# A change to a kernel

A Trainium2 kernel in Tile. Each change is traced through the code before it is run; then its result is given, and at the end why.

## The inputs

From the reference program:

~~~python
kernel_name = 'mk_adaln_ffn_d4_seqx_r4_0d8495'
~~~

The reference program's inputs, by name, type and shape:

~~~text
x: float32 [2, 1024, 256]
cond_1024: float32 [2, 256]
mask_SxS_bk0: bool [1024, 1024]
L0_cond_weight: float32 [256, 256]
L0_ffn_gate_w: float32 [256, 32]
L0_ffn_shared_gate_w: float32 [256, 512]
L0_ffn_shared_up_w: float32 [256, 512]
L0_ffn_shared_down_w: float32 [512, 256]
L0_ffn_routed_gate_w: float32 [32, 256, 512]
L0_ffn_routed_up_w: float32 [32, 256, 512]
L0_ffn_routed_down_w: float32 [32, 512, 256]
L1_cond_Wq: float32 [256, 256]
L1_cond_Wk: float32 [256, 256]
L1_cond_Wv: float32 [256, 256]
L1_cond_Wt: float32 [256, 256]
L1_cond_Wo: float32 [256, 256]
L1_ffn_sim_matrix: float32 [256, 16]
L1_ffn_gates: float32 [16]
L1_ffn_q_proj: float32 [16, 256, 128]
L1_ffn_k_proj: float32 [16, 256, 128]
L1_ffn_v_proj: float32 [16, 256, 128]
L1_ffn_o_proj: float32 [16, 128, 256]
L2_cond_W_router: float32 [8, 512]
L2_cond_router_bias: float32 [8]
L2_cond_s_w1: float32 [2, 512, 256]
L2_cond_s_w3: float32 [2, 512, 256]
L2_cond_s_w2: float32 [2, 256, 512]
L2_cond_r_w1: float32 [8, 256, 256]
L2_cond_r_w2: float32 [8, 256, 256]
L2_ffn_gate_W: float32 [8, 256]
L2_ffn_w1_e: float32 [8, 256, 1024]
L2_ffn_w3_e: float32 [8, 256, 1024]
L2_ffn_w2_e: float32 [8, 1024, 256]
L2_ffn_w1_s: float32 [8, 256, 128]
L2_ffn_w3_s: float32 [8, 256, 128]
L2_ffn_w2_s: float32 [8, 128, 256]
L3_cond_router_W: float32 [512, 8]
L3_cond_router_bias: float32 [8]
L3_cond_w1: float32 [256, 512]
L3_cond_w3: float32 [256, 512]
L3_cond_w2: float32 [512, 256]
L3_cond_W1e: float32 [8, 256, 256]
L3_cond_W2e: float32 [8, 256, 256]
L3_ffn_Wg: float32 [256, 16]
L3_ffn_W1: float32 [16, 256, 512]
L3_ffn_b1: float32 [16, 512]
L3_ffn_W2: float32 [16, 512, 256]
L3_ffn_b2: float32 [16, 256]
~~~

## The kernel

This version passes the check below. Parts that the changes do not touch are left out, as marked.

~~~python
from contextlib import ExitStack
from itertools import chain
import concourse.bass as bass
import concourse.tile as tile
from concourse import mybir
from concourse._compat import with_exitstack
from concourse.masks import make_identity
F32 = mybir.dt.float32
I32 = mybir.dt.int32
U32 = mybir.dt.uint32
U8 = mybir.dt.uint8
BF16 = mybir.dt.bfloat16
AF = mybir.ActivationFunctionType
ALU = mybir.AluOpType
AX = mybir.AxisListType
PSUM = bass.MemoryType.PSUM
DRAM = bass.MemoryType.DRAM
P = 128
D = 256
DR = D + 2
S = 1024
N = 2048
NT = N // P
# ... lines 24 to 29 stand in the diff
class Ctx:
    pass
class Ring:
    def __init__(self, t, n):
        self.t, self.n, self.i, self.held = t, n, 0, set()
    def take(self, m=1, hold=None):
        while self.i + m > self.n or self.held & set(range(self.i, self.i + m)):
            self.i = self.i + 1 if self.i + m < self.n else 0
        i, self.i = self.i, self.i + m
        if hold is not None:
            self.held |= set(range(i, i + m))
            hold += range(i, i + m)
        return self.t[:, i * 1024:(i + m) * 1024]
# ... lines 43 to 45 left out
class Sets:
    def __init__(self, t):
        self.t, self.c = t, {}
    def tile(self, shape, dtype, name, tag):
        i = self.c.get(tag, 0)
        self.c[tag] = i + 1
        j = 2 * ("ew1", "ew3", "ew2").index(tag) + i % 2
        ap = self.t[:, j * 2048:(j + 1) * 2048]
        if dtype != F32:
            ap = ap.bitcast(dtype)
        if len(shape) == 3:
            ap = ap.rearrange("p (a b) -> p a b", b=shape[2])
        return ap
# ... lines 59 to 65 stand in the diff
    make_identity(nc, k.ident)
    k.ones = cp.tile([P, P], F32, name="ones")
    nc.vector.memset(k.ones, 1.0)
    k.before = cp.tile([P, P], F32, name="before")
    nc.gpsimd.affine_select(out=k.before, in_=k.ones, compare_op=ALU.is_ge, fill=0.0,
                            base=-1, pattern=[[1, P]], channel_multiplier=-1)
# ... lines 72 to 76 left out
    nc.gpsimd.affine_select(out=k.hm, in_=k.ones[:, 0:8], compare_op=ALU.is_ge, fill=0.0,
                            base=0, pattern=[[-16, 8]], channel_multiplier=1)
    nc.gpsimd.affine_select(out=k.hm, in_=k.hm, compare_op=ALU.is_ge, fill=0.0,
                            base=15, pattern=[[16, 8]], channel_multiplier=-1)
    ii = k.zero.bitcast(I32)[:, 0:CAP]
    nc.gpsimd.iota(ii, pattern=[[1, CAP]], base=0, channel_multiplier=0)
    k.iota = cp.tile([P, CAP], F32, name="iota")
# ... lines 84 to 87 left out
    nc.gpsimd.iota(it, pattern=[[P, NT]], base=0, channel_multiplier=1)
    k.tok = cp.tile([P, NT], F32, name="tok")
# ... lines 90 to 131 left out
    ixf = pool.tile([P, NT, 8], F32, name=name + "_ixf", tag="ixf")
# ... lines 133 to 138 left out
def _one_hot(k, pool, ixf, n, E, name, tag=None):
    oh = pool.tile([P, NT, E], F32, name=name, tag=tag or name)
# ... lines 141 to 150 left out
def _route(k, pool, psum, M, cum, E, T, nslots, nsets, name):
# ... lines 152 to 159 left out
    cs = pool.tile([P, E], F32, name=name + "_cs", tag="r_cs")
# ... lines 161 to 168 left out
    end = pool.tile([P, E], F32, name=name + "_end", tag="r_end")
    nc.vector.tensor_tensor_scan(end, k.ones[:, 0:E], nt, 0.0, ALU.mult, ALU.add)
    base = pool.tile([P, E], F32, name=name + "_base", tag="r_base")
    nc.vector.tensor_sub(base, end, nt)
    nc.vector.tensor_scalar_mul(base, base, float(T))
    pos = pool.tile([P, NT, E], F32, name=name + "_pos", tag="r_pos")
# ... lines 175 to 178 left out
    of = pool.tile([P, nslots], F32, name=name + "_of", tag="r_of")
# ... lines 180 to 190 left out
    nc.vector.tensor_copy(used, end[0:1, E - 1:E])
    return pos, eid, of, used
def _rows_of(k, pool, oh, pos, E, name, tag=None):
    nc = k.nc
    t = pool.tile([P, NT, E], F32, name=name + "_w", tag="rt")
    nc.vector.tensor_mul(t, oh, pos)
    f = pool.tile([P, NT], F32, name=name + "_f", tag="r_f")
    nc.vector.tensor_reduce(f, t, AX.X, ALU.add)
# ... lines 199 to 204 stand in the diff
                                                              mybir.DependencyReason.DATA))
class Rows:
    def __init__(self, k, ap, zero):
        self.k, self.ap, self.n = k, ap, 0
        self.old, self.new, self.read = [], [], [i.ins.name for i in zero]
    def begin(self):
        self.n += 1
        self.old, self.new, self.read = self.read, [], []
    def scatter(self, rows, idx, ref=None, **end):
# ... lines 214 to 217 left out
        k.tc.declare_no_dep(i.ins, group=group, reason="rows of their own")
# ... lines 219 to 223 left out
    def paced(self, rows, idxs):
        todo = [(rows[:, t, :], idx[:, t:t + 1]) for t in range(NT) for idx in idxs]
        return [lambda ref=None, a=a: self.scatter(*a, ref) for a in todo]
    def load(self, dst, src):
        i = self.k.nc.sync.dma_start(dst, src)
        _after(self.k, i, self.new)
        self.read.append(i.ins.name)
        return i
class Lead:
    def __init__(self, k, routing, at, per):
        self.k, self.at, self.per = k, at, per
        self.n, self.sends, self.made, self.late = 0, [], None, max(at)
        self.parts = routing(self)
        while 0 in self.at:
            self.part()
    def part(self):
        self.at = self.at[1:]
        next(self.parts, None)
# ... lines 242 to 247 stand in the diff
                    self.sends.pop(0)()
        elif self.n > self.late:
            for _ in range(min(self.per, len(self.sends))):
                self.sends.pop(0)(mul)
    def finish(self):
        while self.sends:
# ... lines 254 to 261 stand in the diff
    return k.nc.sync.dma_start(dst.rearrange("(p r) d -> p r d", p=P).rearrange("p (m r) d -> p m (r d)", r=n),
                               _bc(src.rearrange("p r d -> p (r d)"), 1, [P, m, n * d]))
def _token_major(k, psum, src, t, ref=None):
    ps = psum.tile([P, 2, P], F32, name="ps_tm", tag="t", bufs=2)
    for c in range(2):
        i = k.nc.tensor.transpose(ps[:, c, :], src[:, c, t * P:(t + 1) * P], k.ident)
        if ref is not None:
            _behind(k, i, ref)
    return ps.rearrange("p c d -> p (c d)")
def _channel_major(k, psum, rows, ref=None, made=None):
    ps = psum.tile([P, 2, P], F32, name="ps_cm", tag="t", bufs=2)
    for c in range(2):
        i = k.nc.tensor.transpose(ps[:, c, :], rows[:, c * P:(c + 1) * P], k.ident)
        if ref is not None:
            _behind(k, i, ref)
        if made is not None:
            made.append(i)
    return ps
# ... lines 280 to 282 left out
        ps = psum.tile([E, 4, P], F32, name="ps_gt", tag="t", bufs=2)
# ... lines 284 to 287 left out
    ps = psum.tile([P, TB], F32, name="ps_sp", tag="sp", bufs=2)
    k.nc.tensor.matmul(ps, k.sel[0:E, e, :], GT[0:E, tb * TB:(tb + 1) * TB], start=True, stop=True)
    return ps
def _layer0(k):
    nc, A, XT, HT, Xt, Ht = k.nc, k.A, k.XT, k.HT, k.Xt, k.Ht
    E, F, T, NOV = 32, 512, P, 21
    C = 96
    NS = E * C // T
# ... lines 296 to 302 left out
    def weights(src):
        ws = [k.ring.take().rearrange("p (c f) -> p c f", f=f) for f in (F, F, D)]
        for w, n in zip(ws, ("L0_r1", "L0_r3", "L0_r2")):
            sent.append(nc.sync.dma_start(w, A[n][src].rearrange("o (c p) f -> p (o c) f", p=P)))
        return ws
    units = [k.R[:, i * 1024:(i + 1) * 1024] for i in (*range(5, 20), 0, 1)] + \
        [XT[:, c, h * 1024:(h + 1) * 1024] for c in range(2) for h in range(2)] + [HT[:, c, 0:1024] for c in range(2)]
    ws = [[None] * 3 for _ in range(E)]
    kinds = [("L0_r1", F), ("L0_r3", F), ("L0_r2", D)]
    todo = [(e, j) for e in range(E) for j in range(3)]
    def ahead(free, ref=None):
# ... lines 314 to 321 left out
        rp = ctx.enter_context(tc_pool(k, "l0r", 1))
        pool = ctx.enter_context(tc_pool(k, "l0p", 2))
        psum = ctx.enter_context(tc_pool(k, "l0ps", 4, PSUM))
        warm = psum.tile([P, 4, P], F32, name="warm0", tag="mm")
        for _ in range(4):
# ... lines 327 to 334 left out
        hold = []
# ... lines 336 to 367 left out
        def stream(t, mm=None):
# ... lines 369 to 396 left out
        got = []
        shared(0, lead)
        rows, eid, nov, end = got
# ... lines 400 to 402 left out
        slots = Slots(k, pool, psum, ref=sent[-1])
# ... lines 404 to 432 left out
    k.ring.i = 7
# ... lines 434 to 445 left out
        k.ring.held = set(held)
        slots = Slots(k, pool, psum)
# ... lines 448 to 459 left out
        k.ring.i, k.ring.held = free[0], set(free[1])
    def rest(clear=False):
# ... lines 462 to 505 left out
    oh = _one_hot(k, pool, ixf, 0, E, name + "_oh", "s_oh")
# ... lines 507 to 518 left out
    w = pool.tile([P, NT, E], F32, name=name + "_w", tag="rt")
# ... lines 520 to 522 left out
    cs = pool.tile([P, E], F32, name=name + "_cs", tag="s_cs")
# ... lines 524 to 530 left out
    end = pool.tile([P, E], F32, name=name + "_end", tag="s_end")
    nc.vector.tensor_tensor_scan(end, k.ones[:, 0:E], nt, 0.0, ALU.mult, ALU.add)
    base = pool.tile([P, E], F32, name=name + "_base", tag="s_base")
# ... lines 534 to 547 left out
    rows = keep.tile([P, NT], U32, name=name + "_rows", tag="s_rows")
# ... lines 549 to 589 left out
    nc, A = k.nc, k.A
# ... lines 591 to 599 left out
        mm = pool.tile([P, S], U8, name="l1_mm", bufs=2)
# ... lines 601 to 610 left out
    nc.tensor.matmul(pd, k.ones, d1, start=True, stop=True)
# ... lines 612 to 654 left out
        E = 16
# ... lines 656 to 696 left out
    nc, (_, row) = k.nc, _layer1_sums(k)
# ... lines 698 to 702 left out
    nc, XT, Xt = k.nc, k.XT, k.Xt
    E, w = 16, k.w1
# ... lines 705 to 710 left out
        last = i
# ... lines 712 to 714 left out
        for _ in range(n):
# ... lines 716 to 748 left out
            ps = psum.tile([P, TB], F32, name=name, tag="mm")
# ... lines 750 to 781 left out
        at = pool.tile([P, TB], F32, name="s_a")
# ... lines 783 to 862 left out
        hi = _inv_sqrt(nc, pool, hn, [P, 2], "s_hi")
# ... lines 864 to 868 left out
        ixf = pool.tile([P, 2, 8], F32, name="s_ixf")
# ... lines 870 to 938 left out
        col, rows = _layer1_sums(k)
# ... lines 940 to 942 left out
        W1, W3, _ = k.l2
# ... lines 944 to 971 left out
    nc, A, XT, HT = k.nc, k.A, k.XT, k.HT
# ... lines 973 to 1099 left out
    nc, A, XT, HT = k.nc, k.A, k.XT, k.HT
    E = 16
# ... lines 1102 to 1231 left out
def _logits(k, psum, pool, src, w, E, name, dst, func=None, bias=None):
    nc = k.nc
    ps = psum.tile([P, TB], F32, name="ps_lt", tag="mm")
# ... lines 1235 to 1243 left out
        nc.scalar.activation(lt, ps, func, bias=bias)
# ... lines 1245 to 1248 left out
def _behind(k, inst, ref):
    k.tc.add_manual_dep(inst.ins, ref.ins.name,
                        mybir.DependencyInfo(mybir.DependencyClass.NoSync,
                                             mybir.DependencyReason.SCHED_ONLY))
def _warm(k, psum, ref, n, **tile):
    ps = psum.tile([P, TB], F32, name="warm", **(tile or {"tag": "mm"}))
    for _ in range(n):
# ... lines 1256 to 1258 left out
        ref = i
    return ref
def _shared(k, pool, psum, X, tb, W1, W3, W2, nf, hook=None, mid=None):
    nc = k.nc
    cols = slice(tb * TB, (tb + 1) * TB)
    po = [psum.tile([P, 2, D], F32, name="spo%d" % i, tag="o", bufs=2) for i in range(2)]
    mul = None
    def end(f, a, mul, ref):
        for g in range(4):
            mm = nc.tensor.matmul(po[g // 2][:, g % 2, :], a[:, g * P:(g + 1) * P], W2[:, f, :],
                                  start=f == 0 and g % 2 == 0, stop=f == nf - 1,
                                  skip_group_check=True)
            if ref is not None:
                _behind(k, mm, ref)
        if hook:
            hook(f, mul, mm)
# ... lines 1275 to 1278 left out
        for ps, W in ((pg, W1), (pu, W3)):
# ... lines 1280 to 1289 left out
        mul = nc.vector.tensor_mul(a, sg, pu)
# ... lines 1291 to 1295 left out
    cols = slice(0, TB)
    po = [psum.tile([P, 2, D], F32, name="spo%d" % i, tag="o", bufs=2) for i in range(2)]
    todo, last = [], []
# ... lines 1299 to 1301 left out
        for ps, W in ((pg, W1), (pu, W3)):
# ... lines 1303 to 1308 left out
        mul = nc.vector.scalar_tensor_tensor(g, u, bias[:, 2 + n // 4, 0:1], g, ALU.add, ALU.mult)
# ... lines 1310 to 1315 left out
    for n, (f, a, mul) in enumerate(todo):
# ... lines 1317 to 1323 left out
def _back(k, psum, src, dst, t, ref=None):
    ps = psum.tile([P, 2, P], F32, name="ps_bk", tag="t", bufs=2)
# ... lines 1326 to 1331 left out
class Combine:
    def __init__(self, k, pool, psum, rows, dst, dstT, per, lead, nf):
        self.k, self.pool, self.psum, self.rows = k, pool, psum, rows
        self.dst, self.dstT, self.per, self.lead, self.nf = dst, dstT, per, lead, nf
        self.added, self.put = 0, 0
    def add(self, t, ref=None):
# ... lines 1338 to 1343 left out
        self.added = t + 1
# ... lines 1345 to 1355 left out
    def finish(self):
        for t in range(self.added, NT):
            self.add(t)
        for t in range(self.put, NT):
            i = _back(self.k, self.psum, self.dst, self.dstT, t)
        return i
def _name_rows(k, rows, ixf, base):
    k.nc.vector.tensor_scalar_add(rows[:, :, D], k.tok2, float(base))
    k.nc.vector.tensor_copy(rows[:, :, D + 1], ixf[:, :, 0])
class Tokens:
    def __init__(self, k, pool, psum, gate, dst, dstT, nf, next=None):
        self.k, self.pool, self.psum, self.gate = k, pool, psum, gate
        self.dst, self.dstT, self.next = dst, dstT, next
# ... lines 1369 to 1380 stand in the diff
                i = k.nc.vector.tensor_scalar_mul(d, y[:, n, :], g)
            else:
                i = k.nc.vector.scalar_tensor_tensor(d, y[:, n, :], g, d, ALU.mult, ALU.add)
            if ref is not None:
                _behind(k, i, ref)
        self.added = t + 1
    def back(self, t, ref=None):
        _back(self.k, self.psum, self.dst, self.dstT, t, ref)
        self.put = t + 1
    def hook(self, f, mul, mm):
        h, self.h = self.h, self.h + 1
        mul = self.mul = mul or self.mul
# ... lines 1393 to 1399 left out
    def pair(self):
        for t in range(self.added, min(self.added + 2, NT)):
            self.add(t)
        for t in range(self.put, self.added):
            self.back(t)
# ... lines 1405 to 1407 left out
def _slot_weights(k, eid, i, sets, E):
    nc, ns = k.nc, len(sets)
    e = nc.sync.value_load(eid[0:1, i:i + 1], min_val=0, max_val=E)
    new = {} if i < ns else {"cond": e < E}
    e = nc.s_assert_within(e, 0, E - 1, skip_runtime_bounds_check_because="at E the load is skipped")
    for t, a in sets[i % ns]:
        nc.sync.dma_start(t, a[bass.ds(e, 1)].rearrange("o (c p) f -> p (o c) f", p=P), **new)
    return [t for t, _ in sets[i % ns]]
# ... lines 1416 to 1424 stand in the diff
                _behind(self.k, self.load, self.ref)
    def rows(self, i, made=None):
        k, nc, pool = self.k, self.k.nc, self.pool
        self.fetch(i)
# ... lines 1429 to 1435 stand in the diff
            self.dst[i] = pool.tile([P, 1], U32, name="sdst", bufs=5)
            j = nc.vector.scalar_tensor_tensor(self.dst[i], xs[:, D:D + 1], -float(self.base), n,
                                               ALU.add, ALU.add)
# ... lines 1439 to 1451 stand in the diff
        self.turn(lo)
    def stage(self, insts):
        for i in insts:
            if self.last is not None:
                _behind(self.k, i, self.last)
        self.last = insts[-1]
    def fetch(self, i):
        if i < self.hi:
            self.slots.fetch(i)
    def turn(self, i):
        if i < self.hi:
            made = []
# ... lines 1464 to 1470 stand in the diff
        self.close()
        part = next(p)
        while part is not None:
            self.stage(part)
            self.part = part
            part = next(p)
        self.old = i, p
    def close(self):
        if self.old:
            i, p = self.old
            self.stage(next(p))
            self.slots.put(i, next(p))
            self.old = None
# ... lines 1484 to 1503 left out
        a = pool.tile([P, 4 * nh, P], F32, name="fa")
# ... lines 1505 to 1523 left out
class Split:
    def __init__(self, k, pool, psum, slots, F, hi):
        self.k, self.pool, self.psum, self.slots, self.F, self.n = k, pool, psum, slots, F, F // P
        self.hi = hi
        self.xT, self.last, self.old = {}, None, None
# ... lines 1529 to 1532 left out
        self.last = insts[-1]
    def product(self, name, xT, cols, j):
        ps = self.psum.tile([P, self.F], F32, name=name, tag="mm")
# ... lines 1536 to 1539 left out
    def turn(self, a):
        n, nc = self.n, self.k.nc
        pt = self.psum.tile([P, n, P], F32, name="fpt", tag="mm")
        self.stage([nc.tensor.transpose(pt[:, f, :], a[:, f * P:(f + 1) * P], self.k.ident)
                    for f in range(n)])
        aT = self.pool.tile([P, n, P], F32, name="faT", tag="fa")
        nc.vector.tensor_copy(aT[:, 0:n // 2], pt[:, 0:n // 2])
        nc.scalar.copy(aT[:, n // 2:], pt[:, n // 2:])
        return aT
    def end(self, i, aT, cols):
        n, nc = self.n, self.k.nc
        po = self.psum.tile([P, D], F32, name="fpo", tag="o", bufs=2)
        self.stage([nc.tensor.matmul(po[r, :], aT[:, f, r], w[2][:, f, :], start=f == 0,
                                     stop=f == n - 1, skip_group_check=True)
                    for f in range(n) for r, w in cols])
        y = self.pool.tile([P, D], F32, name="ys", bufs=4)
        nc.scalar.copy(y, po)
        self.slots.put(i, y)
    def slot(self, i, cols):
# ... lines 1559 to 1562 left out
        xT = self.xT.pop(i)
# ... lines 1564 to 1568 left out
        a = pool.tile([P, self.F], F32, name="fa", tag="sa")
        mul = nc.vector.tensor_mul(a, sg, pu)
# ... lines 1571 to 1575 left out
    def rows(self, i):
# ... lines 1577 to 1581 left out
        self.xT[i] = self.slots.rows(i, made)
        self.stage(made)
    def finish(self):
        self.end(*self.old)
def _cond_moe(k, name, wr, bias, W1, W3, W2, nf, hold, R1, R2, gate_mult, final, lead, most, next=None):
    nc, A, XT, HT, Xt, Ht = k.nc, k.A, k.XT, k.HT, k.Xt, k.Ht
    rp, pool, psum = k.rp, k.pool, k.psum
# ... lines 1589 to 1597 stand in the diff
        _logits(k, psum, rp, XT, w, E, name, s, AF.Sigmoid, k.small[wr, "b"])
# ... lines 1599 to 1614 stand in the diff
        big = rp.tile([P, NT], F32, name=name + "_big", tag="big")
        nc.vector.tensor_single_scalar(big, den, 1e-9, ALU.is_gt)
# ... lines 1617 to 1619 left out
        nc.vector.tensor_scalar(big, big, -0.5, 0.5, ALU.mult, ALU.add)
        gate = []
        for n in range(2):
            nc.vector.tensor_mul(oh[n], oh[n], s)
            g = rp.tile([P, NT], F32, name=name + "_g%d" % n, tag="g%d" % n)
            nc.vector.tensor_reduce(g, oh[n], AX.X, ALU.add)
            nc.vector.tensor_mul(g, g, den)
            nc.vector.tensor_add(g, g, big)
# ... lines 1628 to 1633 stand in the diff
        else:
            po = _shared(k, pool, psum, XT, tb, W1, W3, W2, nf, hook, mid)
        for i in range(2):
            t = tb * 4 + i * 2
            if added():
                nc.vector.scalar_tensor_tensor(Ht[:, t:t + 2, :], po[i], final, Ht[:, t:t + 2, :],
# ... lines 1640 to 1646 stand in the diff
        lead_.hook(f, mul, mm)
    for tb in range(lead):
# ... lines 1649 to 1657 stand in the diff
    used = nc.values_load(used[0:1, 0:1], min_val=0, max_val=NS)
    slots(0, most)
# ... lines 1660 to 1667 stand in the diff
    c.there = NT
    k.ring.drop(hold)
    if next:
        next.finish(c)
    else:
        c.finish()
def _shared_pieces(k, F, hold):
# ... lines 1675 to 1680 left out
def _shared_weights(k, n1, n3, n2, F, hold):
    ws = _shared_pieces(k, F, hold)
# ... lines 1683 to 1686 left out
def _layer2_ffn(k):
    nc, A, XT, HT, Xt, Ht = k.nc, k.A, k.XT, k.HT, k.Xt, k.Ht
    rp, pool, psum = k.rp, k.pool, k.psum
    E, F, T, NS, base = 8, 1024, P, 39, 4096
    hold = []
    shw = _shared_weights(k, "L2_w1s", "L2_w3s", "L2_w2s", F, hold)
    gw = k.small["L2_gw"]
    sets = []
# ... lines 1695 to 1698 left out
    def routing(lead):
        lg = rp.tile([P, NT, E], F32, name="l2f_lg", tag="lg")
        _logits(k, psum, rp, HT, gw, E, "l2f", lg)
        m8, ixf = _top(nc, rp, lg, E, "l2f")
        _name_rows(k, k.Hr, ixf, base)
        oh = [_one_hot(k, rp, ixf, n, E, "l2f_oh%d" % n, "oh%d" % n) for n in range(2)]
        M = rp.tile([P, NT, E], F32, name="l2f_M", tag="M")
# ... lines 1706 to 1708 left out
        pos, eid, of, used = _route(k, rp, psum, M, cum, E, T, NS, len(sets), "l2f")
        rows = [_rows_of(k, rp, oh[n], pos, E, "l2f_rows%d" % n, "rows%d" % n) for n in range(2)]
        k.x.begin()
        lead.sends = k.x.paced(k.Hr, rows)
# ... lines 1713 to 1718 left out
        gate = []
# ... lines 1720 to 1725 left out
        lead.made = gate, eid, of, used
# ... lines 1727 to 1732 left out
    lead = Lead(k, routing, (2, 4), 2)
    for tb in range(3):
        shared(tb, lead.hook)
    gate, eid, of, used = lead.finish()
    k.t.begin()
    by = Slots(k, pool, psum, of, base)
    def slots(lo, hi):
        series = Series(k, by, lo, hi)
# ... lines 1741 to 1755 left out
    k.l3_hold = []
    k.l3 = _shared_weights(k, "L3_s1", "L3_s3", "L3_s2", 512, k.l3_hold)
    c.finish()
class Last:
    E, F = 16, 512
    K, PARTS = P, 32
    def __init__(self, k):
        self.k, E = k, self.E
# ... lines 1764 to 1772 stand in the diff
        self.val = rp.tile([P, NT], F32, name="l3f_val")
        self.z = rp.tile([P, 4, 2, self.K], BF16, name="l3f_z")
        self.cum = rp.tile([P, NT + 1, E], F32, name="l3f_cum")
        self.acc = rp.tile([P, NT, 7], F32, name="l3f_acc")
        self.ids = rp.tile([P, NT, 2, E], BF16, name="l3f_ids")
# ... lines 1778 to 1790 stand in the diff
        nc.vector.memset(self.acc, 0.0)
        for t in range(NT):
            c = sum((q + 1) * TB - max(t * P, q * TB) for q in range(t // 4, NB) if self.on_act(t))
            c -= P * sum(self.on_act(u) for u in range(4 * (t // 4) + 4) if u <= t)
            nc.gpsimd.memset(self.acc[:, t, 4:5], float(c))
        nc.vector.memset(self.z, 0.0)
        for side, at, v in ((0, self.E, 1.0), (1, self.E, -1.0)):
            nc.vector.memset(self.z[:, :, side, at:at + 1], v)
        for i in range(3):
            nc.vector.memset(self.z[:, :, 0, self.PARTS + 2 * i:self.PARTS + 2 * i + 1], 1.0)
            nc.vector.memset(self.z[:, :, 1, self.PARTS + 2 * i + 1:self.PARTS + 2 * i + 2], -1.0)
# ... lines 1802 to 1808 stand in the diff
    def sides(self, q):
# ... lines 1810 to 1817 stand in the diff
        ts, cols = slice(4 * q, 4 * q + 4), slice(q * TB, (q + 1) * TB)
        got = {}
        def behind(i, ref):
# ... lines 1821 to 1827 stand in the diff
                    i = nc.tensor.matmul(ps[32 * j:32 * j + 32, :], k.small["L3_Wg"][:, c, :],
                                         k.HT[:, c, (4 * q + j) * P:(4 * q + j + 1) * P],
                                         start=c == 0, stop=c == 1, skip_group_check=True)
                    behind(i, mm)
            lt = got["lt"] = pool.tile([P, P], F32, name="l3f_lt")
            nc.scalar.copy(lt, ps)
        def top(mul, mm):
# ... lines 1835 to 1851 left out
        def rows(mul, mm):
            oh, z, v, n = self.oh[:, ts, :], self.z, self.val[:, ts], self.PARTS
# ... lines 1854 to 1882 left out
        def beats(t):
            def unit(mul, mm):
                lo = max(t * P, q * TB)
                own = t >= 4 * q
                n = (q + 1) * TB - lo
                d = psum.tile([P, TB], F32, name="l3f_d", tag="mm")
                left, right = self.sides(t // 4)[0], self.sides(q)[1]
                i = nc.tensor.matmul(d[:, 0:n], left[:, (t % 4) * P:(t % 4 + 1) * P], right[:, TB - n:TB],
                                     start=True, stop=not own, skip_group_check=True)
                behind(i, mm)
# ... lines 1893 to 1899 stand in the diff
                                         accum_out=to)
                else:
                    i = nc.vector.scalar_tensor_tensor(w[:, 0:n], d[:, 0:n], 0.0,
# ... lines 1903 to 1939 stand in the diff
        nc.vector.tensor_reduce(rank, self.acc, AX.X, ALU.add)
        rank16 = k.rp.tile([P, NT], BF16, name="l3f_rank16")
        nc.vector.tensor_scalar_mul(rank16, rank, 0.5)
        ps = k.psum.tile([P, 2, 2, E], F32, name="l3f_pi", tag="t", bufs=2)
        for h in range(2):
            A = k.pool.tile([P, 8, CAP], BF16, name="l3f_A", tag="fa")
            nc.vector.tensor_tensor(A, _bc(k.iota16, 1, [P, 8, CAP]),
                                    _bc(rank16[:, 8 * h:8 * h + 8], 2, [P, 8, CAP]), ALU.is_equal)
# ... lines 1948 to 1953 left out
        self.src, self.dst, _ = self.numbers(ps[:, 0], E, "")
# ... lines 1955 to 1960 left out
        self.ref = _warm(k, k.psum, ref, 10)
        s, d, made = self.numbers(pg, 4, "g")
        self.src, self.dst = ([t[:, i:i + 1] for t, n in ((a, E), (b, 4)) for i in range(n)]
                              for a, b in ((self.src, s), (self.dst, d)))
# ... lines 1965 to 1974 left out
    def numbers(self, ps, n, name):
# ... lines 1976 to 1980 left out
        src = k.rp.tile([P, n], U32, name="l3f_src" + name)
# ... lines 1982 to 1984 left out
        dst = k.rp.tile([P, n], U32, name="l3f_dst" + name)
        return src, dst, nc.vector.tensor_copy(dst, t[2])
    def run(self):
        k, nc, E, F = self.k, self.k.nc, self.E, self.F
        pool, psum, b1 = k.pool, k.psum, k.small["L3_b1"]
        X = k.HT.rearrange("p c n -> p (c n)").rearrange("p (b f) -> p b f", f=2 * D)
        order = [x for i in range(4) for x in (*range(4 * i, 4 * i + 4), E + i)]
        order = order[:-3] + [order[-1]] + order[-3:-1]
        at = {}
        def fetch(n):
            if n < len(order):
                i = order[n]
                at[i] = X[:, (n + 4) % 8, :]
                _gather(k, at[i], k.hx, self.src[i])
# ... lines 1999 to 2005 stand in the diff
            k.tc.declare_no_dep(s.ins, group="out", reason="rows of their own")
            k.tc.add_to_no_dep_group("out", s.ins)
            _after(k, s, self.outs)
        def slot(e, xT):
            W1, W2, _ = self.w[e]
# ... lines 2011 to 2023 left out
        def group(i, xT):
            ws = self.w[4 * i:4 * i + 4]
# ... lines 2026 to 2043 left out
            for f in range(4):
                for g in range(4):
                    nc.tensor.matmul(po[quad[g], :], h[:, f, quad[g]], ws[g][1][:, f, :],
                                     start=f == 0, stop=f == 3, skip_group_check=True)
            return po
        for n in range(5):
# ... lines 2050 to 2056 stand in the diff
                end(i, group(i - E, xT), self.b2g[:, i - E, :])
                for e in range(4 * (i - E), 4 * (i - E) + 4):
                    k.ring.drop(self.w[e][2])
                self.weights()
# ... lines 2061 to 2067 stand in the diff
        return k.tc.tile_pool(name=name, bufs=bufs)
    return k.tc.tile_pool(name=name, bufs=bufs, space=space)
@with_exitstack
def kernel_body(ctx: ExitStack, tc: tile.TileContext, A, out):
    k = Ctx()
    k.tc, k.nc, k.A, k.out = tc, tc.nc, A, out
    nc = k.nc
    k.cp = ctx.enter_context(tc.tile_pool(name="const", bufs=1))
    mp = ctx.enter_context(tc.tile_pool(name="main", bufs=1))
    k.XT = mp.tile([P, 2, N], F32, name="XT")
    k.HT = mp.tile([P, 2, N], F32, name="HT")
    k.acc = mp.tile([P, NT * DR], F32, name="ACC")
    k.ACC = k.acc[:, 0:2 * N].rearrange("p (c s) -> p c s", s=N)
    k.Xr = mp.tile([P, NT, DR], F32, name="Xt")
    k.Xt = k.Xr[:, :, 0:D]
    k.R = mp.tile([P, 20 * 1024], F32, name="ring")
    k.ring = Ring(k.R, 20)
    k.sets = Sets(k.R)
    k.Hr = k.acc.rearrange("p (t d) -> p t d", d=DR)
    k.Ht = k.Hr[:, :, 0:D]
    k.zero = k.Hr[:, NT - 1, :]
    k.zeros = k.Hr[:, NT - 4:, :]
    _consts(k)
    dp = ctx.enter_context(tc.tile_pool(name="rows", bufs=1, space=DRAM))
    k.xbuf = dp.tile([47 * P, DR], F32, name="xbuf")
    k.tbuf = dp.tile([2 * N, D], F32, name="tbuf")
    k.ybuf = dp.tile([47 * P, D], F32, name="ybuf")
    k.hx = dp.tile([N, 2 * D], F32, name="hx")
    with ExitStack() as l1:
        k.pre = l1.enter_context(tc_pool(k, "l1pre", 1))
        _layer0(k)
    k.rp = ctx.enter_context(tc.tile_pool(name="route", bufs=1))
    k.psum = ctx.enter_context(tc.tile_pool(name="ps", bufs=4, space=PSUM))
    with tc.tile_pool(name="work", bufs=2) as k.pool:
# ... lines 2102 to 2158 left out
def kernel(**inputs):
# ... lines 2160 to 2165 left out
    arrays, A = {}, {}
    for name, a in _arrays({n: _np.asarray(v) for n, v in inputs.items()}).items():
        a = _np.ascontiguousarray(a)
        arrays[f"in_{name}"] = a
        A[name] = nc.dram_tensor(f"in_{name}", a.shape, _mybir.dt.from_np(a.dtype), kind="ExternalInput").ap()
# ... lines 2171 to 2175 left out
~~~

## The check

Each version is built for the chip and then run in the instruction-level simulator with its race detector on. The run must end, and the outputs must be finite and agree with the reference within bounds. A version can fail by a data race, a semaphore race, a deadlock, NaN or inf, wrong values, a read of memory that it has not written, or a refusal by the build. The simulator fills memory that was never written with NaN and refuses most reads of bytes that still belong to an earlier tile. Tile gives a tile its slot at its first write; tiles of one tag take their slots in the order in which the code first writes them, while other ready work may be reordered; a deadlock over slots is found when the kernel is built.

## Change 1, to the kernel above

~~~diff
--- before.py
+++ after.py
@@ -24,6 +24,7 @@
 TB = 512
 NB = N // TB
 CAP = 160
+FAR = 12
 NONE = 65536.0
 BIG = 3.4028234663852886e38
 OFF = 3.3895313892515355e38
@@ -59,7 +60,7 @@
 def _bc(ap, axis, shape):
     return ap.unsqueeze(axis).to_broadcast(shape)
 def _wload(nc, t, src):
-    nc.sync.dma_start(t, src.rearrange("(c p) f -> p c f", p=P))
+    return nc.sync.dma_start(t, src.rearrange("(c p) f -> p c f", p=P))
 def _consts(k):
     nc, cp = k.nc, k.cp
     k.ident = cp.tile([P, P], F32, name="ident")
@@ -199,6 +200,59 @@
     u = pool.tile([P, NT], U32, name=name, tag=tag or name)
     nc.vector.tensor_copy(u, f)
     return u
+def _split_rows(k, pool, oh, pos, E, name):
+    nc = k.nc
+    f = pool.tile([P, 2, NT], F32, name=name + "_pf")
+    for n in range(2):
+        t = pool.tile([P, NT, E], F32, name=name + "_w%d" % n, tag="rt")
+        nc.vector.tensor_mul(t, oh[n], pos)
+        nc.vector.tensor_reduce(f[:, n, :], t, AX.X, ALU.add)
+    u = pool.tile([P, 2, NT], U32, name=name + "_pu")
+    nc.vector.tensor_copy(u, f)
+    r = pool.tile([P, 2, NT], U32, name=name + "_pr")
+    nc.vector.tensor_single_scalar(r, u, P - 1, ALU.bitwise_and)
+    nc.vector.tensor_single_scalar(u, u, 7, ALU.logical_shift_right)
+    r16 = pool.tile([P, 2 * NT], BF16, name=name + "_r16")
+    s16 = pool.tile([P, 2 * NT], BF16, name=name + "_s16")
+    nc.vector.tensor_copy(r16, r.rearrange("p n t -> p (n t)"))
+    nc.vector.tensor_copy(s16, u.rearrange("p n t -> p (n t)"))
+    return r16, s16
+def _by_place(k, pool, r16, s16, nslots, room, name):
+    nc = k.nc
+    room = room.bitcast(BF16)
+    A = room[:, 0:2 * NT * P].rearrange("p (i r) -> p i r", r=P)
+    B = room[:, 2 * NT * P:2 * NT * (P + 2 * nslots)].rearrange("p (i c s) -> p i c s", c=2, s=nslots)
+    for i in range(0, 2 * NT, NT // 2):
+        w = slice(i, i + NT // 2)
+        nc.vector.tensor_tensor(A[:, w], _bc(k.iota16[:, 0:P], 1, [P, NT // 2, P]),
+                                _bc(r16[:, w], 2, [P, NT // 2, P]), ALU.is_equal)
+    for n in range(2):
+        w = slice(n * NT, n * NT + NT)
+        nc.vector.tensor_tensor(B[:, w, 1], _bc(k.iota16[:, 0:nslots], 1, [P, NT, nslots]),
+                                _bc(s16[:, w], 2, [P, NT, nslots]), ALU.is_equal)
+        nc.vector.tensor_tensor(B[:, w, 0], B[:, w, 1], _bc(k.th16, 2, [P, NT, nslots]), ALU.mult)
+        nc.vector.tensor_scalar_mul(B[:, w, 1], B[:, w, 1], k.lo[:, n:n + 1])
+    return A, B
+def _tokens_of(k, pool, psum, A, B, nslots, ref, name):
+    nc = k.nc
+    ps = psum.tile([P, 2, nslots], F32, name=name + "_pi", tag="mm")
+    for i in range(2 * NT):
+        mm = nc.tensor.matmul(ps.rearrange("p c s -> p (c s)"), A[:, i], B[:, i].rearrange("p c s -> p (c s)"),
+                              start=i == 0, stop=i == 2 * NT - 1)
+        _behind(k, mm, ref)
+        ref = mm
+    lo, n, a, z = (pool.tile([P, nslots], F32, name=name + "_n%d" % i) for i in range(4))
+    src, dst = (pool.tile([P, nslots], U32, name=name + x) for x in ("_src", "_dst"))
+    nc.vector.tensor_copy(lo, ps[:, 1, :])
+    nc.vector.tensor_scalar(z, ps[:, 0, :], 0.0, NONE, ALU.is_equal, ALU.mult)
+    nc.vector.scalar_tensor_tensor(a, ps[:, 0, :], float(P), lo, ALU.mult, ALU.add)
+    nc.vector.tensor_single_scalar(n, lo, float(P), ALU.is_ge)
+    nc.vector.scalar_tensor_tensor(a, n, -float(P), a, ALU.mult, ALU.add)
+    nc.vector.tensor_scalar(a, a, -float(P), 0.0, ALU.add, ALU.max)
+    nc.vector.tensor_single_scalar(src, a, 2.0, ALU.mult)
+    nc.vector.scalar_tensor_tensor(n, a, 2.0, n, ALU.mult, ALU.add)
+    nc.vector.tensor_tensor(dst, n, z, ALU.add)
+    return src, dst
 def _after(k, inst, names):
     for n in names:
         k.tc.add_manual_dep(inst.ins, n, mybir.DependencyInfo(mybir.DependencyClass.Sync,
@@ -242,6 +296,7 @@
     def hook(self, f, mul, mm):
         self.n += 1
         if self.n in self.at:
+            self.mm = mm
             self.part()
             if not self.at:
                 for _ in range(min(self.per, len(self.sends))):
@@ -254,8 +309,8 @@
             self.sends.pop(0)()
         return self.made
 def _gather(k, rows, src, idx):
-    k.nc.gpsimd.indirect_dma_start(out=rows, out_offset=None, in_=src,
-                                   in_offset=bass.IndirectOffsetOnAxis(ap=idx, axis=0))
+    return k.nc.gpsimd.indirect_dma_start(out=rows, out_offset=None, in_=src,
+                                          in_offset=bass.IndirectOffsetOnAxis(ap=idx, axis=0))
 def _zero_rows(k, dst, src):
     n, d = src.shape[1], dst.shape[1]
     m = dst.shape[0] // P // n
@@ -1369,12 +1424,12 @@
         self.h = self.added = self.put = self.there = 0
         self.done = None
         self.mul = None
-        self.by = [0, 0, 1, 3, 4, 6, 7, 9, 10, 12, 13, 15, 16, 16, 16, 16] if nf == 8 else \
-                  [0, 0, 2, 4, 6, 8, 10, 12]
+        self.by = [0, 0, 1, 3, 4, 6, 7, 9, 10, 12, 13, 15, 16, 16, 16, 16] if not next else \
+                  [0, 0, 2, 4, 6, 8, 10, 12, 14, 16, 16, 16, 16, 16, 16, 16]
     def add(self, t, ref=None):
         k, d = self.k, self.dst[:, t, :]
         y = self.pool.tile([P, 2, D], F32, name="yt", bufs=5)
-        k.t.load(y, k.tbuf[2 * t * P:2 * (t + 1) * P, :].rearrange("(p n) d -> p n d", n=2))
+        self.load = k.t.load(y, k.tbuf[2 * t * P:2 * (t + 1) * P, :].rearrange("(p n) d -> p n d", n=2))
         for n in range(2):
             g = self.gate[n][:, t:t + 1]
             if n == 0 and t >= self.there:
@@ -1416,9 +1471,15 @@
 class Slots:
     def __init__(self, k, pool, psum, of=None, base=0, ref=None):
         self.k, self.pool, self.psum, self.of, self.base, self.ref = k, pool, psum, of, base, ref
-        self.xs, self.dst = {}, {}
-    def fetch(self, i):
-        if i not in self.xs:
+        self.xs, self.dst, self.table = {}, {}, None
+    def fetch(self, i, ref=None):
+        if i not in self.xs and self.table:
+            rows, src, _ = self.table
+            self.xs[i] = rows[:, i % rows.shape[1], :]
+            g = _gather(self.k, self.xs[i], self.k.hx.rearrange("t (h d) -> (t h) d", d=D), src[:, i:i + 1])
+            if ref is not None:
+                _after(self.k, g, [ref.ins.name])
+        elif i not in self.xs:
             self.xs[i] = self.pool.tile([P, DR], F32, name="xs", bufs=4)
             self.load = self.k.x.load(self.xs[i], self.k.xbuf[i * P:(i + 1) * P, :])
             if self.ref is not None:
@@ -1429,7 +1490,9 @@
         xs = self.xs.pop(i)
         xT = pool.tile([P, 2, P], F32, name="xsT", bufs=3)
         turned = nc.vector.tensor_copy(xT, _channel_major(k, self.psum, xs, made=made))
-        if self.of is not None:
+        if self.table:
+            self.dst[i] = self.table[2][:, i:i + 1]
+        elif self.of is not None:
             n = pool.tile([P, 1], F32, name="sn", bufs=3)
             j = nc.vector.tensor_tensor(n, xs[:, D + 1:D + 2], self.of[:, i:i + 1], ALU.not_equal)
             _behind(k, j, turned)
@@ -1439,13 +1502,13 @@
             _behind(k, j, turned)
         return xT
     def put(self, i, y):
-        if self.of is None:
+        if self.of is None and not self.table:
             self.k.nc.scalar.dma_start(self.k.ybuf[i * P:(i + 1) * P, :], y)
         else:
             self.k.t.scatter(y, self.dst.pop(i), bounds_check=2 * N - 1, oob_is_err=False)
 class Series:
-    def __init__(self, k, slots, lo, hi):
-        self.k, self.slots, self.hi = k, slots, hi
+    def __init__(self, k, slots, lo, hi, far=2):
+        self.k, self.slots, self.hi, self.far = k, slots, hi, far
         self.xT, self.last, self.old = {}, None, None
         self.fetch(lo)
         self.fetch(lo + 1)
@@ -1464,7 +1527,7 @@
             self.xT[i] = self.slots.rows(i, made)
             self.stage(made)
     def slot(self, i, products, weights):
-        self.fetch(i + 2)
+        self.fetch(i + self.far)
         p = products(self.xT.pop(i), *weights())
         self.turn(i + 1)
         self.stage(next(p))
@@ -1589,9 +1652,10 @@
     E, T, NS = 8, P, 39
     base = 0 if next else 8192
     w, rb = k.small[wr], k.small[bias]
-    sets = []
+    sets, room = [], []
     for i in range(4):
-        r = k.ring.take(1, hold).rearrange("p (n c f) -> p n c f", n=2, f=D)
+        room.append(k.ring.take(1, hold))
+        r = room[-1].rearrange("p (n c f) -> p n c f", n=2, f=D)
         sets.append([(r[:, 0], A[R1]), (r[:, 1], A[R2])])
     def routing(lead_):
         s = rp.tile([P, NT, E], F32, name=name + "_s", tag="s")
@@ -1599,16 +1663,21 @@
         sel = rp.tile([P, NT, E], F32, name=name + "_sel", tag="lg")
         nc.vector.tensor_tensor(sel, s, _bc(rb, 1, [P, NT, E]), ALU.add)
         _, ixf = _top(nc, rp, sel, E, name)
-        _name_rows(k, k.Xr, ixf, base)
+        if not next:
+            _name_rows(k, k.Xr, ixf, base)
         oh = [_one_hot(k, rp, ixf, n, E, name + "_oh%d" % n, "oh%d" % n) for n in range(2)]
         M = rp.tile([P, NT, E], F32, name=name + "_M", tag="M")
         nc.vector.tensor_add(M, oh[0], oh[1])
         cum = _running(k, rp, M, E, name)
         yield
         pos, eid, of, used = _route(k, rp, psum, M, cum, E, T, NS, len(sets), name)
-        rows = [_rows_of(k, rp, oh[n], pos, E, name + "_rows%d" % n, "rows%d" % n) for n in range(2)]
-        k.x.begin()
-        lead_.sends = k.x.paced(k.Xr, rows)
+        if next:
+            AB = _by_place(k, rp, *_split_rows(k, rp, oh, pos, E, name), NS,
+                           HT.rearrange("p c n -> p (c n)"), name)
+        else:
+            rows = [_rows_of(k, rp, oh[n], pos, E, name + "_rows%d" % n, "rows%d" % n) for n in range(2)]
+            k.x.begin()
+            lead_.sends = k.x.paced(k.Xr, rows)
         nc.vector.tensor_mul(M, M, s)
         den = rp.tile([P, NT], F32, name=name + "_den", tag="den")
         nc.vector.tensor_reduce(den, M, AX.X, ALU.add)
@@ -1628,6 +1697,11 @@
             nc.vector.tensor_scalar_mul(g, g, gate_mult * final)
             gate.append(g)
         lead_.made = gate, eid, of, used
+        if next:
+            yield
+            src, dst = _tokens_of(k, rp, psum, *AB, NS, lead_.mm, name)
+            by.table = HT.rearrange("p c n -> p (c n)").rearrange("p (b f) -> p b f", f=D), src, dst
+            lead_.sends = [lambda ref=None, i=i: by.fetch(i, ref) for i in range(FAR)]
     def shared(tb, hook=None, mid=None, added=lambda: False):
         if nf == 8 and tb == 0:
             po = _shared_first(k, pool, psum, XT, W1, W3, W2, hook)
@@ -1640,7 +1714,8 @@
                                                ALU.mult, ALU.add)
             else:
                 nc.scalar.activation(Ht[:, t:t + 2, :], po[i], AF.Copy, scale=final)
-    lead_ = Lead(k, routing, *((1, 7), 2) if nf == 8 else ((1, 3), 4))
+    by = Slots(k, pool, psum, None, base)
+    lead_ = Lead(k, routing, *((1, 7), 2) if nf == 8 else ((1, 3, 5), 3))
     def hook(f, mul, mm):
         if k.late and lead_.n >= 6:
             k.late.pop(0)(mul)
@@ -1649,9 +1724,10 @@
         shared(tb, hook)
     gate, eid, of, used = lead_.finish()
     k.t.begin()
-    by = Slots(k, pool, psum, of, base)
+    if not next:
+        by.of = of
     def slots(lo, hi):
-        series = Series(k, by, lo, hi)
+        series = Series(k, by, lo, hi, FAR if next else 2)
         for i in range(lo, hi):
             series.slot(i, _gelu_products(k, pool, psum), lambda: _slot_weights(k, eid, i, sets, E))
         series.close()
@@ -1660,8 +1736,9 @@
     with k.tc.If(used > most):
         slots(most, NS)
     if next:
+        next.room = [w for r in room for w in (r.bitcast(BF16)[:, i * TB:(i + 1) * TB] for i in range(4))]
         next.begin()
-    c = Tokens(k, pool, psum, gate, Ht, HT, nf, next)
+    c = Tokens(k, pool, psum, gate, Ht, HT, nf * (NB - lead), next)
     for tb in range(lead, NB):
         c.there = tb * 4
         shared(tb, c.hook, c.hook, lambda: c.added >= tb * 4 + 4)
@@ -1764,9 +1841,19 @@
         rp = k.rp
         self.w = []
         self.parts = [self.chunk(q) for q in range(NB)]
-        self.plan = {5: [0], 6: [0], 7: [0, 1]}
+        self.plan = {5: [0], 6: [0], 7: [0, 1], 8: [1, 0, 0], 9: [1, 2, 0, 0], 10: [2, 1, 1], 11: [2, 1, 1],
+                     12: [1, 1, 1, 1], 13: [2] * 4, 14: [2] * 4, 15: [2] * 4}
+        self.pend, self.beat = [], 0
         k.iota16 = rp.tile([P, CAP], BF16, name="iota16")
         k.nc.vector.tensor_copy(k.iota16, k.iota)
+        k.th16 = rp.tile([P, NT], BF16, name="th16")
+        k.nc.vector.tensor_scalar_add(k.th16, k.iota[:, 0:NT], 1.0)
+        k.lo = rp.tile([P, 2], F32, name="lo")
+        k.nc.vector.tensor_copy(k.lo[:, 0:1], k.tok[:, 0:1])
+        k.nc.vector.tensor_scalar_add(k.lo[:, 1:2], k.tok[:, 0:1], float(P))
+        for q in range(NB):
+            k.nc.sync.dma_start(k.hx[q * TB:(q + 1) * TB, 0:D].rearrange("(t p) d -> p t d", p=P),
+                                k.Xt[:, 4 * q:4 * q + 4, :])
         k.one16 = rp.tile([P, P], BF16, name="one16")
         k.nc.vector.memset(k.one16, 1.0)
         self.oh = rp.tile([P, NT, E], F32, name="l3f_oh")
@@ -1778,13 +1865,15 @@
         self.down = rp.tile([P, E], F32, name="l3f_down")
         self.th = rp.tile([P, NT], F32, name="l3f_th")
         self.outs = []
-    def weights(self):
+    def weights(self, ref=None):
         k = self.k
         while len(self.w) < self.E and k.ring.n - len(k.ring.held) >= 2:
             hold = []
             W1, W2 = (k.ring.take(1, hold).rearrange("p (c f) -> p c f", f=f) for f in (self.F, D))
             for w, n in ((W1, "L3_W1"), (W2, "L3_W2")):
-                _wload(k.nc, w, k.A[n][len(self.w)])
+                i = _wload(k.nc, w, k.A[n][len(self.w)])
+                if ref is not None:
+                    _behind(k, i, ref)
             self.w.append((W1, W2, hold))
     def begin(self):
         k, nc = self.k, self.k.nc
@@ -1802,7 +1891,6 @@
         nc.vector.memset(self.cum[:, 0, :], 0.0)
         nc.vector.tensor_scalar(self.down, k.iota[:, 0:self.E], -1.0, float(self.E), ALU.mult, ALU.add)
         nc.vector.tensor_scalar_add(self.th, k.iota[:, 0:NT], 1.0)
-        nc.sync.dma_start(k.hx[:, D:2 * D].rearrange("(t p) d -> p t d", p=P), k.Xt)
         self.weights()
     def on_act(self, t):
         return t % 2 == 1
@@ -1810,8 +1898,14 @@
         x = self.k.HT[0:self.K, 0, q * TB:(q + 1) * TB].bitcast(BF16)
         return x[:, 0:TB], x[:, TB:2 * TB]
     def at(self, h, mul, mm):
+        self.end(mul, mm)
         for q in self.plan.get(h, ()):
             self.parts[q].pop(0)(mul, mm)
+    def end(self, mul, mm):
+        pend, self.pend, i = self.pend, [], None
+        for p in pend:
+            i = p(mul, mm) or i
+        return i
     def chunk(self, q):
         k, nc, E = self.k, self.k.nc, self.E
         pool, psum = k.pool, k.psum
@@ -1821,7 +1915,7 @@
             if ref is not None:
                 _behind(k, i, ref)
         def logits(mul, mm):
-            nc.sync.dma_start(k.hx[cols, 0:D].rearrange("(t p) d -> p t d", p=P), k.Ht[:, ts, :])
+            nc.scalar.dma_start(k.hx[cols, D:2 * D].rearrange("(t p) d -> p t d", p=P), k.Ht[:, ts, :])
             ps = psum.tile([P, P], F32, name="l3f_pt", tag="mm")
             for c in range(2):
                 for j in range(4):
@@ -1893,7 +1987,11 @@
                 if own:
                     nc.tensor.matmul(d[:, 0:P], k.ident16, k.not16, start=False, stop=True,
                                      skip_group_check=True)
-                w = pool.tile([P, TB], BF16, name="l3f_b", tag="xs", bufs=4)
+                if q < NB - 1:
+                    w = self.room[self.beat % len(self.room)]
+                    self.beat += 1
+                else:
+                    w = pool.tile([P, TB], BF16, name="l3f_b", tag="xs", bufs=4)
                 to = self.acc[:, t, q:q + 1]
                 if self.on_act(t):
                     nc.scalar.activation(w[:, 0:n], d[:, 0:n], AF.Sign, bias=k.minus, scale=2.0 ** 30,
@@ -1903,37 +2001,48 @@
                                                        k.two.to_broadcast([P, n]), ALU.is_gt, ALU.mult,
                                                        accum_out=to)
                     behind(i, mul)
-                if t == 0:
-                    got["cs"] = psum.tile([P, TB], F32, name="l3f_cs", tag="o", bufs=2)
-                nc.tensor.matmul(got["cs"][:, TB - n:TB], k.one16, w[:, 0:n], start=t == 0,
-                                 stop=t == 4 * q + 3, skip_group_check=True)
-                if t == 4 * q + 3:
-                    less = pool.tile([1, TB], F32, name="l3f_less", tag="fa")
-                    nc.scalar.activation(less, got["cs"][0:1, :], AF.Copy, scale=-1.0)
+                ws = got.setdefault("ws", [])
+                ws.append((t, n, w))
+                def total(mul, mm):
+                    for t, n, w in ws:
+                        if t == 0:
+                            got["cs"] = psum.tile([P, TB], F32, name="l3f_cs",
+                                                  **(dict(tag="mm") if q < NB - 1 else dict(tag="o", bufs=2)))
+                        i = nc.tensor.matmul(got["cs"][:, TB - n:TB], k.one16, w[:, 0:n], start=t == 0,
+                                             stop=t == 4 * q + 3, skip_group_check=True)
+                        behind(i, mm)
+                    ws.clear()
+                    if t == 4 * q + 3:
+                        got["less"] = pool.tile([1, TB], F32, name="l3f_less", tag="fa")
+                        nc.scalar.activation(got["less"], got["cs"][0:1, :], AF.Copy, scale=-1.0)
+                        self.pend.append(turn)
+                def turn(mul, mm):
                     ps = psum.tile([P, 4], F32, name="l3f_pc", tag="t", bufs=2)
                     for j in range(4):
-                        i = nc.tensor.matmul(ps[:, j:j + 1], less[:, j * P:(j + 1) * P], k.ones[0:1, 0:1],
-                                         start=True, stop=True, skip_group_check=True)
+                        i = nc.tensor.matmul(ps[:, j:j + 1], got["less"][:, j * P:(j + 1) * P],
+                                             k.ones[0:1, 0:1], start=True, stop=True, skip_group_check=True)
+                        behind(i, mm)
                     nc.vector.tensor_copy(self.acc[:, ts, 6], ps)
                     return i
+                if q == NB - 1 or t == 4 * q + 3:
+                    self.pend.append(total)
             return unit
         return [logits, top, rows] + [beats(t) for t in range(4 * q + 4)]
     def finish(self, c):
         k, nc, E = self.k, self.k.nc, self.E
         self.b2 = k.XT.rearrange("p c n -> p (c n)").rearrange("p (e f) -> p e f", f=D)
         for e in range(E):
-            nc.sync.dma_start(self.b2[:, e, :], k.A["L3_b2"][e:e + 1].to_broadcast([P, D]))
-        self.weights()
-        p0, p1, p2, p3 = self.parts
-        todo = [c.pair, c.pair, p1[0:1], p2[0:1], p3[0:1], p0, p2[1:2], p1[1:2], p3[1:2], p1[2:], p2[2:3],
-                p3[2:3], p2[3:], p3[3:]]
-        ref = None
-        for x in todo:
-            if callable(x):
-                x()
-            else:
-                for p in x:
-                    ref = p(None, None) or ref
+            i = nc.sync.dma_start(self.b2[:, e, :], k.A["L3_b2"][e:e + 1].to_broadcast([P, D]))
+            _behind(k, i, c.load)
+        self.weights(c.load)
+        assert c.added == NT
+        c.pair()
+        ref = self.end(None, None)
+        for p in self.parts:
+            while p:
+                p.pop(0)(None, None)
+                ref = self.end(None, None) or ref
+        ref = self.end(None, None) or ref
         ref = _warm(k, k.psum, ref, 6)
         assert c.put == NT
         rank = k.rp.tile([P, NT], F32, name="l3f_rank")
@@ -1999,7 +2108,7 @@
         def end(i, po, b2):
             y = pool.tile([P, D], F32, name="ys", bufs=4)
             nc.vector.tensor_tensor(y, po, b2, ALU.add)
-            nc.vector.tensor_tensor(y, y, at[i][:, D:2 * D], ALU.add)
+            nc.vector.tensor_tensor(y, y, at[i][:, 0:D], ALU.add)
             s = nc.gpsimd.indirect_dma_start(
                 out=k.out, out_offset=bass.IndirectOffsetOnAxis(ap=self.dst[i], axis=0),
                 in_=y, in_offset=None, bounds_check=N - 1, oob_is_err=False)
@@ -2050,7 +2159,7 @@
             fetch(n)
         for n, i in enumerate(order):
             xT = pool.tile([P, 2, P], F32, name="xsT", bufs=3)
-            nc.vector.tensor_copy(xT, _channel_major(k, psum, at[i], self.ref))
+            nc.vector.tensor_copy(xT, _channel_major(k, psum, at[i][:, D:2 * D], self.ref))
             if i < E:
                 end(i, slot(i, xT), self.b2[:, i, :])
             else:
@@ -2061,7 +2170,7 @@
             fetch(n + 5)
 def _layer3(k):
     last = Last(k)
-    _cond_moe(k, "l3c", "L3_wr", "L3_rb", *k.l3, k.l3_hold, "L3_r1", "L3_r2", 1.0, 1.0 / 3.0, 3, 37, last)
+    _cond_moe(k, "l3c", "L3_wr", "L3_rb", *k.l3, k.l3_hold, "L3_r1", "L3_r2", 1.0, 1.0 / 3.0, 2, 37, last)
     last.run()
 def tc_pool(k, name, bufs, space=None):
     if space is None:
~~~

### Trace

1. The hunks, in order.
- `FAR = 12`; `_wload` and `_gather` return their instruction.
- `_split_rows`, `_by_place` and `_tokens_of` are new. They use small route tiles, HT as bf16 room, and one PSUM tile of tag `mm`.
- `Lead.hook` stores `self.mm`.
- `Tokens` picks `by` from `next` and keeps `self.load`.
- `Slots` gains `table` (rows in HT, gathers from `hx`); `Series` gains `far`.
- `_cond_moe` records `room` (four ring units), has a third routing part, creates `by` early and sets `next.room`.
- `Last` has a longer plan, `pend`, `th16`, `lo`, early writes of `hx[:, 0:D]`, and `weights(ref)`.
- H moves to `hx[:, D:2D]`. Beats write to `room`, and their column sums are deferred through `total` and `turn`. `finish` is rewritten.
- `run` swaps the halves it reads, and lead goes from 3 to 2.

2. Do the `hx` halves agree? X goes to columns 0:D and H to D:2D. `run` transposes `at[i][:, D:2 * D]` and adds `at[i][:, 0:D]`. The slot gather views `hx` as 4096 rows of 256 with index `2.0 * a`, the X half of token a. X is written in `__init__`, ahead of every gather. Agreed.

3. Is the decoded token right? A filled place gives ps[:,0] = t+1 and ps[:,1] = p+128n. Then a = 128(t+1)+p+128n, less 128n, less 128, which is 128t+p. `src` is 2a and `dst` is 2a+n, matching tbuf's `(p n)` reading. An empty place gives a = max(-128, 0) = 0, src 0 and dst 65536, beyond `2 * N - 1`. The bf16 values reach 255, 16 and 127, all exact in 8 significant bits. The index arithmetic holds.

4. Room in HT: it is 8192 bf16 wide. A takes 32*128 = 4096. B takes 32*2*39 = 2496 and ends at 6592. The gathers overwrite A and B, but their index comes from the matmuls that read them, so they follow. The PSUM tile is 2*39*4 = 312 bytes, in one bank, with start only at i == 0. All operands of these DVE operations are in SBUF except single PSUM reads; in the `scalar_tensor_tensor` on `ps[:, 0, :]`, `lo` is in SBUF. Legal.

5. Gather ring: 4096/256 = 16 rows. Series(0, 37) at i = 0 fetches 12, at i = 4 fetches 16 into row 0, whose slot 0 was turned long before, and at i = 24 fetches 36 into row 4. The tail under `If` uses rows 5 and 6. Reuse distance is never under four slots.

6. Lead: with nf = 4 and two chunks there are 8 hooks. Parts run at 1, 3 and 5. Twelve sends go three at a time at 5, 6, 7 and 8. `made` is set in part two. `by` exists before the generator first runs.

7. Tokens: the former eight-entry list served one chunk, and now 16 entries serve two. At h = 7 `by` is 12, so after tb = 2 `c.added >= 12` holds and `po` is added onto rows 8 to 11, begun by `tensor_scalar_mul` because there = 8. h = 9 gives 16, matching `assert c.added == NT`. The lines of `Tokens.hook` that pace `back` are left out, so whether chunk 2 is in HT by h = 9 cannot be checked in print.

8. Plan counts. Chunk 0 has 3+4 = 7 parts: h5, h6, h7, two at h8, two at h9. Chunk 1 has 11: h7, h8, h9, then 2, 2, 4. Chunk 2 has 15: h9, h10, h11, then 4 at each of h13, h14 and h15. All of them are used up. Rows of chunks 0, 1 and 2 come at h7, h9 and h11, ahead of the beats that need them.

9. Beat buffers: `next.room` holds 4*4 = 16 pieces of 512 bf16. Chunk 0 uses pieces 0..3 and chunk 1 uses 4..11. Chunk 2's twelve beats (numbers 12 to 23) use 12..15 and 0..7. Does a piece get rewritten before its sum? Chunk 0's `total` is queued at h9 and issued at the start of h10. Chunk 1's is queued at h12 and issued at h13, where `self.end(mul, mm)` comes before the pops. Both precede reuse.

10. What about chunk 2's sum? Its `total` is appended when t == 4*2+3 = 11, the last beat at h = 15. `end` for h = 15 ran before the pops, and h = 15 is the last hook (two chunks of eight). So `pend == [total]` when the loop ends, with `ws` naming twelve pieces of the four ring units.

11. Who owns those units then? They were taken by `room.append(k.ring.take(1, hold))`. After the loop comes `k.ring.drop(hold)`, then `next.finish(c)`. `finish` issues the `b2` loads, then `self.weights(c.load)`, `c.pair()`, and only then `ref = self.end(None, None)`. So the weights loads stand in the program before the matmuls that read `w`.

12. Does `weights` reach these units? The loop runs while `k.ring.n - len(k.ring.held) >= 2` and fewer than 16 experts are loaded. `begin` already took what was free, leaving at most one unit. The drop frees the four room units plus the shared weights' units. With three of those (one each for 256x512, 256x512 and 512x256), 7+1 = 8 are free, so four experts take all eight. If `begin` left none, only one of seven stays free. Experts number 6+4 = 10, below 16. At least three room units are overwritten by `L3_W1`/`L3_W2`, and chunk 2 has pieces in at least two of them.

13. Does any ordering rescue it? `_behind(k, i, ref)` only places the load after `c.load`. Dependencies follow code order: the load waits for the beat that wrote the piece, and the later matmul `k.one16, w[:, 0:n]` waits for the load. It is neatly synchronised, with no race, but it reads fp32 weights as bf16.

14. What value results? Every second bf16 is the low half of an fp32 weight, whose exponent bits are effectively random if the weights are full-precision draws. About one in 256 is inf or NaN, and each sum spans 128 partitions and several beats, so many columns of `l3f_cs` become inf or NaN. `less` carries them through `turn` into `self.acc[:, ts, 6]`, and `rank` reduces over them. Tokens 1024..1535 get no valid rank, so their places are missing from the index product.

15. The other deferred parts: chunk 3's beats use the `xs` tiles with `total` issued by the `end` after each, and the last `turn` comes in the final `end`, which returns its matmul. Those are sound. The local `t` in `total` is bound by its own loop.

16. Weighing: no build fault or race was found. The overwritten pieces of step 13 are met on every schedule, since code order fixes them. NaN or inf on the way is the forecast. Finite wrong ranks would be the form only if the low halves of the weights were benign.

Verdict before the run: it produces NaN or inf (chance of passing: 6 in 100).

### Result

The version produced NaN or inf.

~~~text
NonfiniteError: ring_65 has 135 nan elements, 0.20599365234375%
~~~

## Trying a fix

Steps 11 to 14 found it: `ring_65` is a ring piece; 135 at 0.20599365234375% makes 65536 elements, 128 by 512, and half of those over 256 is 128. The repair must issue chunk 2's `total` before `self.weights(c.load)` refills the units; moving `self.end` supplies that order.

~~~diff
--- before.py
+++ after.py
@@ -2035,8 +2035,8 @@
             i = nc.sync.dma_start(self.b2[:, e, :], k.A["L3_b2"][e:e + 1].to_broadcast([P, D]))
             _behind(k, i, c.load)
+        ref = self.end(None, None)
         self.weights(c.load)
         assert c.added == NT
         c.pair()
-        ref = self.end(None, None)
         for p in self.parts:
             while p:
~~~

The matmuls of `total` now precede the loads in code order, so each load waits for their reads of its unit. `turn` still comes in the `end` after the first popped part, and `less` stays in its `fa` tile meanwhile. No tile is added. The main risk is hidden: the left-out pacing of `back` in `Tokens.hook` may leave chunk 2's HT columns late at h = 9. That is less likely than a clean run. Chance of passing: 83 in 100.

The patched version passed the check.

The run confirms the order: with the pending sum issued ahead of the refill, the check passes. On the check's inputs the late `back` that the forecast feared did not show, though its left-out lines stay unread. The patch cures the fault and keeps the change's deferral. The printed code shows no second place to mend. The patched version was not run on a chip.

## Why change 1 failed

Dependencies follow code order, so a reader placed after a refill gets the refill's bytes, however well the two are synchronised. `k.ring.drop(hold)`, whose lines are left out, is by its use bookkeeping and knows nothing of a read that still waits in `self.pend`. In the original kernel each sum was issued with its beat, and `w` was a pool tile outside the ring. The program orders the load before the matmul, so a chip would sum weight bits too (not run).

The trace in hindsight. Steps 10 to 12 decided it: the pending `total`, the drop, and the refill before `end`. The recount agrees: beats 12 to 23 use pieces 12..15 and 0..7, which lie in three of the four units; if `begin` left one unit over, 7+1 = 8 free units take four experts, and if it left none, the refill still reaches at least two of those three. That `at` is called for every h up to 15 rests on left-out lines of `Tokens.hook`; the run agrees with it. The message names the ring but no instruction; that moving one line cured it bears out the matmul as the reader.

Step 7 left the pacing of `back` open because those lines are not printed. The patched version passes with the pacing untouched, so it did no harm on the check's inputs. Step 14's ranks were not needed for the failure, since the checker stopped at the ring's contents.

To carry over. When a read is deferred to a later call and its operand lives in hand-managed storage, run the queue to its last trip and check that no refill of the bytes that the read needs stands in the code before the call that issues it. An earlier release alone does no harm: in the patched version the drop still comes first.
